# A change to a kernel

A Trainium2 kernel in raw Bass. Each change is traced through the code before it is run; then its result is given, and at the end why.

## The inputs

The reference program's inputs, by name, type and shape:

~~~text
x: float32 [4, 256, 128]
ctx_1024: float32 [4, 1601, 128]
L0_xattn_Wq: float32 [128, 128]
L0_xattn_bq: float32 [128]
L0_xattn_Wk: float32 [128, 128]
L0_xattn_bk: float32 [128]
L0_xattn_Wv: float32 [128, 128]
L0_xattn_bv: float32 [128]
L0_xattn_Wo: float32 [128, 128]
L0_xattn_bo: float32 [128]
L0_ffn_Wr: float32 [8, 128]
L0_ffn_W1: float32 [8, 128, 512]
L0_ffn_b1: float32 [8, 512]
L0_ffn_Wo: float32 [512, 128]
L0_ffn_bo: float32 [128]
L0_ffn_gamma: float32 [128]
L0_ffn_beta: float32 [128]
~~~

## The kernel

This version passes the check below. Parts that the changes do not touch are left out, as marked.

~~~python
from contextlib import ExitStack
import numpy as np
import concourse.bass as bass
from concourse import mybir
F32 = mybir.dt.float32
BF16 = mybir.dt.bfloat16
I32 = mybir.dt.int32
ALU = mybir.AluOpType
ACT = mybir.ActivationFunctionType
AX = mybir.AxisListType
P = 128
B, L, D = 4, 256, 128
NK = 1601
H, DH = 16, 8
TOPK = NK // 2
NI, NE = 512, 8
KC = 13
KR = NK - (KC - 1) * P
QT = L // P
G = 2 * QT
NG = B * H * QT // G
NT = B * H * QT
RING = 3
HR = 8
VD = DH + 1
PART = DH * 3
NSEG = 8
SEG = NK // NSEG
NV = 24
AIM = 8
LEAN = 0.2
SHIFT = 1.0
SLOPE = 1.0 / (2 * NK * 0.4)
STIFF0, STIFF1 = 400.0, 600.0
AIMED = float(NK - 2 * (TOPK - AIM))
XC = 2
XN = 7
XB = 3
BISECT = 48
BIG = 1e30
LOST = 1024.0
MOST = P * (int(LOST) + 1)
QSCALE = float(1.0 / np.sqrt(DH))
def build(nc, x, ctx, ctxT, WqT, bq, WkT, bk, WvT, bv, WoT, bo, WrT, W1, b1, Wf, bf, gamma, beta,
          ident_in, blocks_in, heads_in, ranks_in, firsts_in, adds_in, picks_in, out):
    with ExitStack() as es:
        def sb(name, shape, dt=F32):
            return es.enter_context(nc.sbuf_tensor(name, shape, dt))
        def sem(name):
            return es.enter_context(nc.semaphore(name))
        k_parts = nc.dram_tensor("k_parts", [B * H * PART, NK], BF16).ap()
        q_parts = [nc.dram_tensor(f"q_parts{g}", [B * H * PART, L], BF16).ap() for g in range(3)]
        tops = nc.dram_tensor("tops", [NG, P, G * 2], BF16).ap()
        SN, PN = RING * G * NK, KC * L
        arena = sb("arena", [P, SN + 2 * PN])
        S = arena[:, 0:SN]
        PT = [arena[:, SN + i * PN:SN + (i + 1) * PN].rearrange("p (c q) -> p c q", c=KC) for i in range(2)]
# ... lines 58 to 61 left out
        kst = kst_flat[:].rearrange("p (a k) -> p a k", a=HR)
        qst = sb("qst", [P, HR, L], BF16)
        V_all = sb("V_all", [P, KC, B * H * VD])
        parts = [sb(f"parts{i}", [P, L]) for i in range(2)]
        adds = sb("adds", [P, VD])
        heads_q = sb("heads_q", [P, NG * G * VD])
        cand = sb("cand", [P, G, NSEG * 8])
        top = sb("top", [P, G, NV])
        hit = sb("hit", [P, G, NV - 1])
        pick = sb("pick", [P, 2 * G, NV - 1])
        sums = sb("sums", [P, 2 * G])
        thr4, nxt = sums[:, 0:G], sums[:, G:2 * G]
        found = sb("found", [P, G])
        c_one4 = sb("c_one4", [P, G])
        rank = sb("rank", [P, G])
        seg8 = sb("seg8", [P, G])
        bad = sb("bad", [P, G])
        bad2 = sb("bad2", [P, G])
        badf = sb("badf", [1, 1])
        badi = sb("badi", [1, G + 1], I32)
        mx = sb("mx", [P, 2, G])
        shift = sb("shift", [P, NT])
        unit = sb("unit", [P, NT])
        nunit = sb("nunit", [P, NT])
        base = sb("base", [P, NT])
        trial = sb("trial", [P, NT])
        thr = sb("thr", [P, NT])
        nmax = sb("nmax", [P, NT])
        sgn = [sb(f"sgn{i}", [P, NT]) for i in range(2)]
        c_neg = sb("c_neg", [P, G])
        f_off, w_off, i_off = (sb(n, [P, G]) for n in ("f_off", "w_off", "i_off"))
        slope, goal = sb("slope", [P, G]), sb("goal", [P, G])
        f_at = sb("f_at", [P, G])
        f_lo, f_hi, f_u, gain = (sb(n, [P, QT]) for n in ("f_lo", "f_hi", "f_u", "gain"))
        top_w = sb("top_w", [P, G])
        top_hl = sb("top_hl", [P, G, 2], BF16)
        lo, hi, mid, cnt, keep, w0, w1, w2 = (sb(n, [P, 1]) for n in ("lo", "hi", "mid", "cnt", "keep", "w0", "w1", "w2"))
# ... lines 99 to 102 left out
        firsts = sb("firsts", [P, NE])
        ones = sb("ones", [P, 1])
        wo = sb("wo", [P, D])
        wr = sb("wr", [P, NE])
# ... lines 107 to 109 left out
        ps = es.enter_context(nc.psum_tensor("ps", [P, 8, 512], F32))
        psf = ps[:].rearrange("p a b -> p (a b)")
        used = [0]
        def carve(n, dt=F32):
            a = arena[:, used[0]:used[0] + n]
            used[0] += n
            if dt == BF16:
                a = a.bitcast(BF16)
            return a
        wq, wk, wv, bvb, blocks = (carve(D) for _ in range(5))
        cT = [carve(NK) for _ in range(2)]
# ... lines 121 to 145 left out
        T = QT * P
        def carve_from(slot):
            used[0] = slot * G * NK
        def each(n, m=B):
            return [carve(n) for _ in range(m)]
        def tiles(arr):
            return [a.rearrange("p (t d) -> p t d", t=QT) for a in arr]
        carve_from(2)
        xb = each(T)
# ... lines 155 to 172 left out
        def w1_at(e, c):
            return (V_all[:, e, c * P:c * P + P] if c < 3 else
                    V_all[:, NE + e // 3, e % 3 * P:e % 3 * P + P])
        kfree = kst_flat[:].bitcast(F32)
# ... lines 177 to 224 left out
        s_badr = sem("s_badr")
        s_badc = sem("s_badc")
        s_bad = sem("s_bad")
        s_sel = sem("s_sel")
# ... lines 229 to 258 left out
        s_oc = sem("s_oc")
        s_mk = sem("s_mk")
        s_xm = sem("s_xm")
        s_xu = sem("s_xu")
        s_gl = sem("s_gl")
        s_dn = sem("s_dn")
        s_ads = sem("s_ads")
        s_st2 = sem("s_st2")
        s_sd2 = sem("s_sd2")
        s_fin = sem("s_fin")
        s_out = sem("s_out")
        NW = 6
        NCONST = 9
        ps_parts = ps[:, 7, 0:L]
        ps_heads = ps[:, 7, L:L + QT * VD]
        def ps_x(x):
            return ps[:, 4 + x % XB, :]
        def ps_bad(g):
            return ps_x(g * 2 * XN)[0:1, 0:G]
        CHAIN = [0, 1, 2, 6]
        UP = [0, 0, 4, 0]
        def ps_chain(b):
            return ps[:, CHAIN[b], 0:T]
        def ps_up(b, c):
            return ps[:, UP[b] + c // 2, c % 2 * T:c % 2 * T + T]
        ps_down = ps[:, 7, 0:T]
        ps_mask = ps[:, 2, 0:T]
        def S_at(g, k, a=0, n=NK):
            at = (g % RING * G + k) * NK + a
            return S[:, at:at + n]
        def S_dyn(g, k):
            return S[:, bass.ds(k * NK + g % RING * G * NK, NK)]
        def col(t, n=1):
            return slice(t, t + n)
        def col_dyn(g, k):
            return bass.ds(k + g * G, 1)
        def stages(s):
            return [0 <= s - i < NG for i in range(5)] + [s + 1 < NG]
        block = es.enter_context(nc.Block())
        @block.sync
        def _(sp):
            def column(vec):
                return vec.rearrange("(p a) -> p a", a=1)
            full = (KC - 1) * P
            def stacked(n):
                if n >= HR:
                    sp.wait_ge(s_x, XN * (n - HR + 1))
                if n >= 1:
                    sp.wait_ge(s_stk, 96 * n)
                rows = slice(n * PART, (n + 1) * PART)
                for g in range(3):
                    at = slice(PART * g, PART * (g + 1))
                    sp.dma_start(kst[at, n % HR, :], k_parts[rows, :]).then_inc(s_stk, 16)
                    sp.dma_start(qst[at, n % HR, :], q_parts[g][rows, :]).then_inc(s_stk, 16)
            def highest(g):
                sp.wait_ge(s_tw, g + 1)
                sp.dma_start(tops[g], top_hl[:].rearrange("p k c -> p (k c)")).then_inc(s_tst, 16)
                sp.wait_ge(s_tst, 16 * (g + 1))
                if g >= 1:
                    sp.wait_ge(s_tld, 64 * g)
                for a in range(2):
                    for c in range(2):
                        sp.dma_start(qst[3 * PART + c:3 * PART + c + 1, (g * 2 + a) % HR, :].rearrange("o (t p) -> o t p", p=P),
                                     tops[g].rearrange("p (o k c) -> c o k p", o=1, c=2)[c, :, a * QT:(a + 1) * QT, :],
                                     allow_slow_non_contiguous=True).then_inc(s_tld, 16)
            def inputs(b):
                if b >= 2:
                    sp.wait_ge(s_m, b - 1)
                    sp.wait_ge(s_pxn, b - 1)
                i = b % 2
                sp.dma_start(cT[i], ctxT[b * D:b * D + D, :]).then_inc(s_pin[i], 16)
                sp.dma_start(xin[i], x[b * L:b * L + L, :].rearrange("(t p) d -> p t d", p=P)).then_inc(s_pin[i], 16)
                sp.dma_start(cx[i][:, 0:KC - 1, 0:D],
                             ctx[b * NK:b * NK + full, :].rearrange("(c p) d -> p c d", p=P)).then_inc(s_pin[i], 16)
                sp.dma_start(cx[i][0:KR, KC - 1, 0:D], ctx[b * NK + full:(b + 1) * NK, :]).then_inc(s_pin[i], 16)
# ... lines 334 to 366 left out
            def epilogue_loads(s):
                if s == NG - 1:
                    sp.wait_ge(s_av, NT // QT // B * (B - 1))
                    sp.dma_start(V_all[:, 0:NE, 0:3 * P], W1[:, :, 0:3 * P].rearrange("e d n -> d e n")).then_inc(s_ew, 16)
                    for e in range(0, NE, 3):
                        n = min(3, NE - e)
                        sp.dma_start(V_all[:, NE + e // 3, 0:n * P].rearrange("p (e n) -> p e n", e=n),
                                     W1[e:e + n, :, 3 * P:].rearrange("e d n -> d e n")).then_inc(s_ew, 16)
                if s == NG:
                    sp.wait_ge(s_msk, G * (NG - RING + 1))
                    for b in range(B):
                        sp.dma_start(xb[b].rearrange("p (n d) -> p n d", n=QT),
                                     x[b * T:b * T + T, :].rearrange("(n p) d -> p n d", p=P)).then_inc(s_ex, 16)
                    sp.dma_start(b1s[0:NE, :], b1).then_inc(s_ew, 16)
                    sp.wait_ge(s_x, 2 * XN * (NG - 2))
                    sp.dma_start(picks, picks_in).then_inc(s_epk, 16)
                if s == NG + 2:
                    sp.wait_ge(s_msk, NT)
                    for dst, src in ((bfb, bf), (gab, gamma), (beb, beta)):
                        sp.dma_start(dst, src.rearrange("(a d) -> a d", a=1).broadcast_to([P, D])).then_inc(s_late, 16)
                if s == NG + 1:
                    sp.wait_ge(s_msk, G * (NG - RING + 2))
                    sp.dma_start(wfs, Wf.rearrange("(c p) d -> p c d", p=P)).then_inc(s_ew, 16)
            for s in range(NG + 4):
                on = stages(s)
                if on[1]:
                    highest(s - 1)
                if on[5]:
                    stacked(2 * s + 2)
                    stacked(2 * s + 3)
                else:
                    epilogue_loads(s)
            for b in range(B):
                sp.wait_ge(s_fin, b + 1)
                sp.dma_start(out[b * T:b * T + T, :].rearrange("(n p) d -> p n d", p=P),
                             ey[b].rearrange("p (n d) -> p n d", n=QT)).then_inc(s_out, 16)
            sp.wait_ge(s_out, 16 * B)
        @block.gpsimd
        def _(pool):
            for i in range(2):
                pool.memset(cx[i][:, :, D:D + 1], 1.0)
            pool.memset(ones[:], 1.0)
            pool.memset(eps5[:], 1e-5)
            pool.memset(eps12[:], 1e-12)
            pool.memset(c_one4[:], 1.0)
            pool.memset(c_neg[:], -1.0)
            pool.memset(V_all[:].rearrange("p c (a d) -> p (c a) d", d=VD)[:, :, DH:VD], 1.0)
            pool.drain().then_inc(s_cset1, 1)
            pool.memset(kst_flat[64:P, :], 1.0)
            pool.drain().then_inc(s_cset, 1)
            def highest(g):
                c = col(g * G, G)
                pool.wait_ge(s_nm, g + 1)
                if g >= 1:
                    pool.wait_ge(s_tst, 16 * g)
                pool.tensor_tensor(top_w[:], nmax[:, c], shift[:, c], ALU.add)
                pool.drain()
                pool.tensor_copy(top_hl[:, :, 0], top_w[:])
                pool.drain()
                pool.tensor_tensor(top_hl[:, :, 1], top_w[:], top_hl[:, :, 0], ALU.subtract).then_inc(s_tw, 1)
            def weigh(f, stiff):
                pool.tensor_tensor(i_off[:], f, f, ALU.mult)
                pool.drain()
                pool.tensor_scalar(i_off[:], i_off[:], stiff, None, ALU.add)
                pool.drain()
                pool.tensor_tensor(i_off[:], i_off[:], c_neg[:], ALU.pow)
                pool.drain()
                pool.tensor_tensor(w_off[:], f, i_off[:], ALU.mult)
                pool.drain()
            def first_step(g, h):
                pool.wait_ge(s_cnt[0], G * g + (h + 1) * QT)
                for j in range(QT):
                    t = g * G + h * QT + j
                    pool.tensor_scalar(trial[:, col(t)], sgn[0][:, col(t)], nunit[:, col(t)], base[:, col(t)],
                                       ALU.mult, ALU.add).then_inc(s_thr[1], 1)
            def after_first(g):
                pool.tensor_scalar(f_off[:], sgn[0][:, col(g * G, G)], -1.0, AIMED, ALU.mult, ALU.add)
                pool.drain()
                weigh(f_off[:], STIFF0)
            def gains(f, h):
                for j in range(QT):
                    k = h * QT + j
                    pool.tensor_scalar(gain[:, col(j)], f[:, col(k)], w_off[:, col(k)], 1.0, ALU.mult, ALU.add)
            def second_step(g, h):
                pool.wait_ge(s_cnt[1], G * g + (h + 1) * QT)
                c, k = col(g * G + h * QT, QT), col(h * QT, QT)
                pool.tensor_scalar(f_at[:, k], sgn[1][:, c], -1.0, AIMED, ALU.mult, ALU.add)
                pool.drain()
                gains(f_at, h)
                pool.tensor_tensor(f_u[:], f_at[:, k], unit[:, c], ALU.mult)
                pool.drain()
                pool.tensor_scalar(gain[:], gain[:], 0.4, 2.2, ALU.max, ALU.min)
                pool.drain()
                for j in range(QT):
                    t = g * G + h * QT + j
                    pool.tensor_scalar(trial[:, col(t)], f_u[:, col(j)], gain[:, col(j)], trial[:, col(t)],
                                       ALU.mult, ALU.add).then_inc(s_thr[2], 1)
                pool.tensor_tensor(slope[:, k], gain[:], unit[:, c], ALU.mult)
                pool.drain()
            def after_second(g):
                pool.tensor_tensor(goal[:], trial[:, col(g * G, G)], unit[:, col(g * G, G)], ALU.add)
                weigh(f_at[:], STIFF1)
            def third_step(g, h):
                pool.wait_ge(s_cnt[2], G * g + (h + 1) * QT)
                c, k = col(g * G + h * QT, QT), col(h * QT, QT)
                pool.tensor_scalar(f_off[:, k], sgn[0][:, c], -1.0, AIMED, ALU.mult, ALU.add)
                pool.tensor_scalar(f_lo[:], sgn[0][:, c], LEAN - 1, AIMED * (1 - LEAN), ALU.mult, ALU.add)
                pool.tensor_scalar(f_hi[:], sgn[0][:, c], -1 - LEAN, AIMED * (1 + LEAN), ALU.mult, ALU.add)
                pool.drain()
                gains(f_off, h)
                for j in range(QT):
                    pool.tensor_scalar(f_u[:, col(j)], f_lo[:, col(j)], f_hi[:, col(j)], slope[:, col(h * QT + j)],
                                       ALU.max, ALU.mult)
                pool.drain()
                pool.tensor_scalar(gain[:], gain[:], 0.4, 2.2, ALU.max, ALU.min)
                pool.drain()
                for j in range(QT):
                    t = g * G + h * QT + j
                    pool.tensor_scalar(trial[:, col(t)], f_u[:, col(j)], gain[:, col(j)], goal[:, col(h * QT + j)],
                                       ALU.mult, ALU.add).then_inc(s_thr[3], 1)
            def settle(g):
                n = NV - 1
                pool.wait_ge(s_top, g + 1)
                pool.tensor_tensor(hit[:], ranks[:].unsqueeze(1).broadcast_to([P, G, n]),
                                   rank[:].unsqueeze(2).broadcast_to([P, G, n]), ALU.subtract)
                pool.tensor_tensor(bad2[:], top[:, :, 1], trial[:, col(g * G, G)], ALU.subtract)
                pool.drain()
                pool.tensor_scalar(hit[:], hit[:], 0.0, None, ALU.is_equal)
                pool.tensor_scalar(bad2[:], bad2[:], 0.0, None, ALU.is_lt)
                pool.drain()
                pool.tensor_tensor(pick[:, 0:G, :], hit[:], top[:, :, 0:n], ALU.mult)
                pool.tensor_tensor(pick[:, G:2 * G, :], hit[:], top[:, :, 1:n + 1], ALU.mult)
                pool.drain()
                while n > 3:
                    m = (n + 1) // 2
                    pool.tensor_tensor(pick[:, :, 0:n - m], pick[:, :, 0:n - m], pick[:, :, m:n], ALU.add)
                    pool.drain()
                    n = m
                pool.tensor_tensor(pick[:, :, 0], pick[:, :, 0], pick[:, :, 1], ALU.add)
                pool.drain()
                pool.tensor_tensor(sums[:], pick[:, :, 0], pick[:, :, 2], ALU.add)
                pool.drain()
                pool.tensor_tensor(bad[:], seg8[:], thr4, ALU.subtract)
                pool.tensor_scalar(found[:], thr4, 0.0, None, ALU.is_gt)
                pool.tensor_tensor(thr[:, col(g * G, G)], thr4, c_one4[:], ALU.mult)
                pool.tensor_tensor(nxt, nxt, thr4, ALU.subtract)
                pool.drain()
                pool.tensor_scalar(bad[:], bad[:], 0.0, None, ALU.is_lt)
                pool.tensor_scalar(nxt, nxt, 0.0, None, ALU.is_equal)
                pool.drain()
                pool.tensor_tensor(bad[:], bad[:], bad2[:], ALU.mult)
                pool.drain()
                pool.tensor_tensor(bad[:], bad[:], found[:], ALU.mult)
                pool.drain()
                pool.tensor_scalar(bad[:], bad[:], -LOST, LOST, ALU.mult, ALU.add)
                pool.drain()
                pool.tensor_tensor(bad[:], bad[:], nxt, ALU.add).then_inc(s_badr, 1)
            pool.wait_ge(s_st0, B)
            for s in range(NG + 4):
                on = stages(s)
                if on[1]:
                    first_step(s - 1, 0)
                    first_step(s - 1, 1)
                    after_first(s - 1)
                    highest(s - 1)
                if s == NG:
                    pool.wait_ge(s_ex, 16 * B)
                    for h in range(B):
                        pool.tensor_tensor(xb[h].rearrange("p (n d) -> p n d", n=QT),
                                           xb[h].rearrange("p (n d) -> p n d", n=QT),
                                           bob[:].unsqueeze(1).broadcast_to([P, QT, D]), ALU.add).then_inc(s_exb, 1)
                if on[1]:
                    second_step(s - 1, 0)
                    second_step(s - 1, 1)
                    after_second(s - 1)
                    third_step(s - 1, 0)
                    third_step(s - 1, 1)
                if on[2]:
                    settle(s - 2)
                if s == NG:
                    pool.wait_ge(s_epk, 16)
                    pool.tensor_copy(picks_b, picks).then_inc(s_epb, 1)
            pool.wait_ge(s_late, 48)
            for h in range(B):
                pool.wait_ge(s_xn, h + 1)
                for dst, src, vec in ((xnb, xn2, bfb), (x1b, x1, beb)):
                    pool.tensor_tensor(dst[h].rearrange("p (n d) -> p n d", n=QT),
                                       src[h].rearrange("p (n d) -> p n d", n=QT),
                                       vec.unsqueeze(1).broadcast_to([P, QT, D]), ALU.add).then_inc(s_ads, 1)
        @block.scalar
        def _(act):
            act.wait_ge(s_cset1, 1)
            act.wait_ge(s_w, 16 * NW)
            for b in range(B + 1):
                if b < B:
# ... lines 562 to 580 left out
            def count(g, r, k):
                t = g * G + k
                if r == 0:
                    if k == 0 and g >= 1:
                        act.wait_ge(s_cnt[3], G * g)
                    act.wait_ge(s_ev, t + 1)
                else:
                    act.wait_ge(s_thr[r], t + 1)
                act.activation(signs[:, k, :], S_at(g, k), ACT.Sign, bias=trial[:, col(t)], scale=-1.0,
                               accum_out=sgn[r % 2][:, col(t)]).then_inc(s_cnt[r], 1)
            def weights(g, i):
                x = g * 2 * XN + i
                h, j = i // XN, i % XN
                if j == 0 and g >= 1:
                    act.wait_ge(s_av, (g - 1) * 2 + h + 1)
                act.wait_ge(s_x, x + 1)
                n, m = (XC, P) if j < XN - 1 else (KC - XC * j, KR)
                act.activation(PT[h][0:m, XC * j:XC * j + n, :],
                               ps_x(x)[0:m, 0:n * L].rearrange("p (c q) -> p c q", c=n), ACT.Exp).then_inc(s_exp, 1)
            def copy_parts(g, h):
                n = g * 2 + h
                act.wait_ge(s_av, n + 1)
                if n >= 2:
                    act.wait_ge(s_cb, n - 1)
                act.activation(parts[h][:], ps_parts, ACT.Copy).then_inc(s_pt, 1)
            def heads_out(g, h):
                n = g * 2 + h
                act.wait_ge(s_cb, n + 1)
                act.activation(heads_q[:, n * QT * VD:(n + 1) * QT * VD], ps_heads, ACT.Copy).then_inc(s_ao, 1)
            def heads_back(h):
                act.wait_ge(s_hb, h + 1)
                act.activation(ecnT[h], ps_chain(h), ACT.Copy).then_inc(s_hc, 1)
            def deviation(h):
                act.wait_ge(s_st1, h + 1)
                act.activation(estd[h], eag[h][:, :, 1], ACT.Sqrt, bias=eps5[:]).then_inc(s_sd1, 1)
            def normed_T(h):
                act.wait_ge(s_xt, h + 1)
                act.activation(xnT2[h], ps_chain(h), ACT.Copy).then_inc(s_xc, 1)
            def choice_T(h):
                act.wait_ge(s_ot, h + 1)
                act.activation(oneT_b[h], ps_chain(h)[0:NE, :], ACT.Copy)
                act.activation(oneT[h], ps_chain(h)[0:NE, :], ACT.Copy).then_inc(s_oc, 1)
            def gelu(h):
                act.wait_ge(s_xu, NE * (h + 1))
                for c in range(NI // P):
                    act.activation(hT[h][:, c, :], ps_up(h, c), ACT.Gelu).then_inc(s_gl, 1)
            def last_deviation(h):
                act.wait_ge(s_st2, h + 1)
                act.activation(estd[h], eag[h][:, :, 1], ACT.Sqrt, bias=eps12[:]).then_inc(s_sd2, 1)
            def early_parts(s, k):
                for b in range(B - 1):
                    if (s, k) == (NG, 1):
                        heads_back(b)
                    if (s, k) == (NG, 2):
                        deviation(b)
                    if (s, k) == (NG, 3):
                        normed_T(b)
                    if (s, k) == (NG + 1, 0):
                        choice_T(b)
                if (s, k) == (NG + 3, 0):
                    gelu(0)
            for s in range(NG + 4):
                on = stages(s)
                def counts(r, h):
                    if on[1]:
                        for k in range(h * QT, h * QT + QT):
                            count(s - 1, r, k)
                def exps(first, last):
                    if on[3]:
                        for i in range(first, last):
                            weights(s - 3, i)
# ... lines 652 to 689 left out
        def _(pe):
            pe.wait_ge(s_w, 16 * NW)
            def values(b, first, last, done):
                if first == 0:
                    pe.wait_ge(s_pin[b % 2], 64 * (b // 2 + 1))
                    if b > 0:
                        pe.wait_ge(s_vbc, b)
                else:
                    pe.wait_ge(s_vac, b + 1)
                for c in range(first, last):
                    m = P if c < KC - 1 else KR
                    mm = pe.matmul(ps[0:m, 4 + (c - first) // 4, (c - first) % 4 * D:(c - first) % 4 * D + D],
                                   cT[b % 2][:, c * P:c * P + m], wv, start=True, stop=True)
                mm.then_inc(done, 1)
            def keys(b, first):
                if b > 0:
                    pe.wait_ge(s_kc, b)
                for c in range(first, first + 2):
                    n = min(512, NK - 512 * c)
                    mm = pe.matmul(ps[:, c, 0:n], wk, cT[b % 2][:, 512 * c:512 * c + n], start=True, stop=True)
                if first == 2:
                    mm.then_inc(s_k, 1)
            def moments_by_k(b):
                pe.wait_ge(s_mc, b + 1)
                pe.matmul(ps[:, 7, 0:D], gram[:, 0:D], wk, start=True, stop=True)
                pe.matmul(ps[0:1, 7, D:2 * D], gram[:, D:D + 1], wk, start=True, stop=True)
                pe.matmul(ps[:, 7, 2 * D:2 * D + 1], wk, gram[:, D:D + 1], start=True, stop=True).then_inc(s_mk2, 1)
            def covariance(b):
                pe.wait_ge(s_mk2c, b + 1)
                pe.matmul(ps[:, 7, 0:D], wk, t1, start=True, stop=False)
                pe.matmul(ps[:, 7, 0:D], krow[0:1, :], nkrow[0:1, :], start=False, stop=True).then_inc(s_cv, 1)
            def spread(b):
                pe.wait_ge(s_cvc, b + 1)
                pe.wait_ge(s_qp, b + 1)
                pe.matmul(ps[:, 6, 0:L], cov, qf[b % 2], start=True, stop=True).then_inc(s_z, 1)
            def variance(b):
                pe.wait_ge(s_zc, b + 1)
                for t in range(QT):
                    q = slice(t * P, t * P + P)
                    pe.matmul(ps[:, 7, t * 32:t * 32 + H], zq[:, q], heads1[:], start=True, stop=True)
                    mm = pe.matmul(ps[:, 7, t * 32 + H:t * 32 + 2 * H], qf[b % 2][:, q], mb, start=True, stop=True)
                mm.then_inc(s_vm, 1)
            def queries(b):
# ... lines 733 to 736 left out
                if b == 0:
                    pe.wait_ge(s_cset1, 1)
                else:
                    pe.wait_ge(s_vmc, b)
                for c in range(KC):
                    m = P if c < KC - 1 else KR
                    mm = pe.matmul(ps[:, 7, 0:D + 1], cx[b % 2][0:m, c, 0:D], cx[b % 2][0:m, c, :],
                                   start=(c == 0), stop=(c == KC - 1))
                mm.then_inc(s_m, 1)
                pe.wait_ge(s_pxc, b + 1)
                pe.matmul(ps[:, 6, 0:L], wq, xnT, start=True, stop=True).then_inc(s_q, 1)
            for b in range(B + 1):
                if b < B:
# ... lines 750 to 767 left out
            def weights(g, i):
                x = g * 2 * XN + i
                h, j = i // XN, i % XN
                n = g * 2 + h
                if i == 0:
# ... lines 773 to 777 left out
                for c in range(XC * j, min(XC * j + XC, KC)):
                    m = P if c < KC - 1 else KR
                    q = (c - XC * j) * L
                    pe.matmul(ps_x(x)[0:m, q:q + L], kst[0:3 * PART + 2, n % HR, c * P:c * P + m],
                              qst[0:3 * PART + 2, n % HR, :], start=True, stop=False)
                    for t in range(QT):
                        mm = pe.matmul(ps_x(x)[0:m, q + t * P:q + t * P + P], drop[h * QT + t][:, c * P:c * P + m],
                                       ident_b[:], start=False, stop=(t == QT - 1))
                mm.then_inc(s_x, 1)
            def values_of(g, h):
                n = g * 2 + h
                pe.wait_ge(s_exp, (n + 1) * XN)
                if n >= 1:
                    pe.wait_ge(s_ao, n)
                else:
                    pe.wait_ge(s_pz, 1)
                for c in range(KC):
                    m = P if c < KC - 1 else KR
                    at = c % 4 * 32
                    mm = pe.matmul(ps_parts[at:at + VD, :], V_all[0:m, c, n * VD:n * VD + VD], PT[h][0:m, c, :],
                                   start=(c < 4), stop=(c >= KC - 4))
                mm.then_inc(s_av, 1)
            def add_parts(g, h):
                n = g * 2 + h
                pe.wait_ge(s_pt, n + 1)
                for t in range(QT):
                    mm = pe.matmul(ps_heads[:, t * VD:t * VD + VD], parts[h][:, t * P:t * P + P], adds[:],
                                   start=True, stop=True)
                mm.then_inc(s_cb, 1)
            def marks(g):
                pe.wait_ge(s_badr, g + 1)
                if g >= 1:
                    pe.wait_ge(s_exp, g * 2 * XN - XB + 1)
                pe.matmul(ps_bad(g), ones[:], bad[:], start=True, stop=True).then_inc(s_badc, 1)
            def scores(s, k):
                t = s * G + k
                n = s * 2 + k // QT
                if k % QT == 0:
                    pe.wait_ge(s_stk, 96 * (n + 1))
                if t >= 1:
                    pe.wait_ge(s_ev, t)
                for a in range(0, NK, 512):
                    m = min(512, NK - a)
                    mm = pe.matmul(psf[:, a:a + m], qst[0:3 * PART, n % HR, k % QT * P:k % QT * P + P],
                                   kst[0:3 * PART, n % HR, a:a + m], start=True, stop=True)
                mm.then_inc(s_sc, 1)
            def heads_back(h):
                pe.wait_ge(s_hn, h + 1)
                if h == 3:
                    pe.wait_ge(s_exp, 2 * XN * NG)
                for t in range(QT):
                    mm = pe.transpose(ps_chain(h)[:, t * P:t * P + P], ecn[h][:, t * P:t * P + P], ident[:])
                mm.then_inc(s_hb, 1)
            def project(h):
                pe.wait_ge(s_hc, h + 1)
                for t in range(QT):
                    mm = pe.matmul(ps_chain(h)[:, t * P:t * P + P], ecnT[h][:, t * P:t * P + P], wo[:],
                                   start=True, stop=True)
                mm.then_inc(s_wo, 1)
            def normed_T(h):
                pe.wait_ge(s_xn, h + 1)
                for t in range(QT):
                    mm = pe.transpose(ps_chain(h)[:, t * P:t * P + P], xn2[h][:, t * P:t * P + P], ident[:])
                mm.then_inc(s_xt, 1)
            def route(h):
                pe.wait_ge(s_xc, h + 1)
                for t in range(QT):
                    mm = pe.matmul(ps_chain(h)[:, t * NE:t * NE + NE], xnT2[h][:, t * P:t * P + P], wr[:],
                                   start=True, stop=True)
                mm.then_inc(s_rt, 1)
            def choice_T(h):
                pe.wait_ge(s_one, h + 1)
                for t in range(QT):
                    mm = pe.transpose(ps_chain(h)[0:NE, t * P:t * P + P], eone[h][:, t, :], ident[:])
                mm.then_inc(s_ot, 1)
            def mask(h, e):
                if h + e == 0:
                    pe.wait_ge(s_epb, 1)
                if e == 0:
                    pe.wait_ge(s_oc, max(h + 1, 3))
                if h + e > 0:
                    pe.wait_ge(s_xm, h * NE + e)
                pe.matmul(ps_mask, picks_b[:, e * P:e * P + P], oneT_b[h], start=True, stop=True).then_inc(s_mk, 1)
            def up(h, e):
                if e == 0:
# ... lines 863 to 866 left out
                    if h == 2:
                        pe.wait_ge(s_exp, 2 * XN * NG)
                    if h == 3:
                        pe.wait_ge(s_gl, 2 * NI // P)
# ... lines 871 to 880 left out
            def down(h):
                pe.wait_ge(s_gl, NI // P * (h + 1))
                if h == 0:
                    pe.wait_ge(s_ao, 2 * NG)
                else:
                    pe.wait_ge(s_st2, h)
                for t in range(QT):
                    for c in range(NI // P):
                        mm = pe.matmul(ps_down[:, t * P:t * P + P], hT[h][:, c, t * P:t * P + P], wfs[:, c, :],
                                       start=(c == 0), stop=(c == NI // P - 1))
                mm.then_inc(s_dn, 1)
            def early_parts(s, k):
                for b in range(B - 1):
                    if (s, k) == (NG, 0):
                        heads_back(b)
                    if (s, k) == (NG, 1):
                        project(b)
                    if (s, k) == (NG, 2):
                        normed_T(b)
                    if (s, k) == (NG, 3):
                        route(b)
                if (s, k) == (NG + 1, 0):
                    for b in range(B - 1):
                        choice_T(b)
                if s == NG + 1 and k > 0:
                    up(0, k - 1)
                if s == NG + 2:
                    up(0, 3 + k)
                if (s, k) == (NG + 3, 0):
                    up(0, 7)
            scores(0, 0)
            for s in range(NG + 4):
                on = stages(s)
                def exps(first, last):
                    if on[3]:
                        for i in range(first, last):
                            weights(s - 3, i)
                if on[4]:
                    values_of(s - 4, 1)
                if on[4]:
                    add_parts(s - 4, 1)
                if on[3]:
                    marks(s - 3)
                exps(0, 3)
                if on[0]:
                    scores(s, 1)
                exps(3, 6)
                if s >= NG:
                    early_parts(s, 0)
                if on[0]:
                    scores(s, 2)
                exps(6, 9)
                if s >= NG:
                    early_parts(s, 1)
                if on[3]:
                    values_of(s - 3, 0)
                if on[0]:
                    scores(s, 3)
                exps(9, 12)
                if on[3]:
                    add_parts(s - 3, 0)
                if s >= NG:
                    early_parts(s, 2)
                exps(12, 14)
                if on[5]:
                    scores(s + 1, 0)
                if s >= NG:
                    early_parts(s, 3)
            down(0)
            up(1, 0)
            heads_back(3)
            up(1, 1)
            project(3)
            up(1, 2)
            up(1, 3)
            normed_T(3)
# ... lines 957 to 969 left out
        def _(dve):
            dve.wait_ge(s_cset1, 1)
            def x_statistics(b):
                dve.wait_ge(s_pin[b % 2], 64 * (b // 2 + 1))
                for t in range(QT):
                    dve.bn_stats(stats[:, t, :], xin[b % 2][:, t, :])
                dve.drain()
                for t in range(QT):
                    ins = dve.bn_aggr(agg[:, t, :], stats[:, t, :])
                ins.then_inc(s_pst, 1)
            def norm_x(b):
                dve.wait_ge(s_psd, b + 1)
                dve.reciprocal(rstd, rstd)
                dve.drain()
                for t in range(QT):
                    ins = dve.tensor_scalar(xn[:, t, :], xin[b % 2][:, t, :], agg[:, t, 0:1], rstd[:, t:t + 1],
                                            ALU.subtract, ALU.mult)
                ins.then_inc(s_pxn, 1)
# ... lines 988 to 1000 left out
            def copy_moments_by_k(b):
                dve.wait_ge(s_mk2, b + 1)
                dve.tensor_copy(t1, ps[:, 7, 0:D])
                dve.tensor_copy(krow[0:1, :], ps[0:1, 7, D:2 * D])
                dve.tensor_scalar(nkrow[0:1, :], ps[0:1, 7, D:2 * D], -1.0, None, ALU.mult)
                dve.tensor_tensor(kb, ps[:, 7, 2 * D:2 * D + 1], bkc[:], ALU.add)
                dve.drain()
                dve.tensor_scalar(mb, heads1[:], kb, None, ALU.mult).then_inc(s_mk2c, 1)
            def mask_covariance(b):
                dve.wait_ge(s_cv, b + 1)
                dve.tensor_tensor(cov, ps[:, 7, 0:D], blocks, ALU.mult).then_inc(s_cvc, 1)
            def copy_spread(b):
                dve.wait_ge(s_z, b + 1)
                dve.tensor_tensor(zq, ps[:, 6, 0:L], qf[b % 2], ALU.mult).then_inc(s_zc, 1)
            def copy_variance(b):
                dve.wait_ge(s_vm, b + 1)
                st = ps[:, 7, 0:QT * 32].rearrange("p (t s) -> p t s", t=QT)
                dve.tensor_copy(mean, st[:, :, H:2 * H])
                dve.tensor_scalar(var, st[:, :, 0:H], 0.0, None, ALU.max).then_inc(s_vmc, 1)
            def search_starts(b):
                dve.wait_ge(s_sg, b + 1)
                c = bass.ds(b * H * QT, H * QT)
                by_t = lambda arr: arr[:, c].rearrange("p (h t) -> p t h", t=QT)
                dve.tensor_scalar(by_t(unit), sig, SLOPE, None, ALU.mult)
                dve.tensor_scalar(by_t(nunit), sig, -SLOPE, None, ALU.mult)
                dve.tensor_scalar(by_t(base), sig, SHIFT + SLOPE * AIMED, None, ALU.mult)
                dve.tensor_scalar(by_t(trial), sig, SHIFT, None, ALU.mult)
                dve.scalar_tensor_tensor(by_t(shift), sig, SHIFT, mean, ALU.mult, ALU.subtract).then_inc(s_st0, 1)
            def key_residual(b, i):
                if i == 0:
                    dve.wait_ge(s_kc, b + 1)
                    dve.tensor_tensor(kres, kf[b % 2], kp[b % 2][0], ALU.subtract).then_inc(s_kr, 1)
                else:
                    dve.wait_ge(s_k1, b + 1)
                    dve.tensor_tensor(kp[b % 2][2], kres, kp[b % 2][1], ALU.subtract).then_inc(s_kp, 1)
            def query_parts(b):
                dve.wait_ge(s_m, b + 1)
                dve.tensor_scalar(gram, ps[:, 7, 0:D + 1], 1.0 / NK, None, ALU.mult).then_inc(s_mc, 1)
                dve.wait_ge(s_q, b + 1)
                if b >= 2:
# ... lines 1041 to 1081 left out
            def select(g, k):
                t = g * G + k
                dve.wait_ge(s_cnt[3], t + 1)
                sc = S_at(g, k)
                dve.scalar_tensor_tensor(y[k % 2][:], sc, trial[:, col(t)], sc, ALU.is_le, ALU.mult)
            def candidates(k):
                dve.drain()
                for i in range(NSEG):
                    e = (i + 1) * SEG if i < NSEG - 1 else NK
                    dve.max(cand[:, k, 8 * i:8 * i + 8], y[k % 2][:, i * SEG:e])
# ... lines 1092 to 1107 left out
            def bisect(g, k):
# ... lines 1109 to 1120 left out
                with dve.Fori(0, BISECT):
                    dve.tensor_tensor(mid[:], lo[:], hi[:], ALU.add)
                    dve.drain()
                    dve.tensor_scalar(mid[:], mid[:], 0.5, None, ALU.mult)
                    dve.drain()
                    dve.tensor_scalar(y[0][:], sc, mid[:], None, ALU.is_ge, ALU.add, accum_out=cnt[:])
                    dve.drain()
                    dve.tensor_scalar(keep[:], cnt[:], TOPK - 0.5, None, ALU.is_ge)
                    dve.drain()
                    dve.tensor_scalar(w0[:], keep[:], 1.0, BIG, ALU.subtract, ALU.mult)
# ... lines 1131 to 1140 left out
            def break_tie(g, k, above, under):
                sc = S_dyn(g, k)
                dve.tensor_scalar(y[0][:], sc, hi[:], None, above, ALU.add, accum_out=cnt[:])
                dve.drain()
                dve.tensor_scalar(keep[:], cnt[:], -1.0, float(TOPK), ALU.mult, ALU.add)
# ... lines 1146 to 1158 left out
            def by_tile(a):
                return a.rearrange("p (n d) -> p n d", d=D)
            def divide(h):
                a = h * H * QT
                dve.drain()
                dve.wait_ge(s_ao, 2 * NG // B * (h + 1))
                hq = heads_q[:, a * VD:(a + H * QT) * VD].rearrange("p (a t d) -> p t a d", t=QT, d=VD)
                dve.reciprocal(rz[h].rearrange("p (t a) -> p t a", t=QT), hq[:, :, :, DH])
                dve.drain()
                for t in range(QT):
                    ins = dve.tensor_tensor(ecn[h][:, t * P:t * P + P].rearrange("p (a d) -> p a d", d=DH),
                                            hq[:, t, :, 0:DH],
                                            rz[h][:, t * H:t * H + H].unsqueeze(2).broadcast_to([P, H, DH]), ALU.mult)
                ins.then_inc(s_hn, 1)
            def statistics(src, h):
                for t in range(QT):
                    dve.bn_stats(est[h][:, t, :], src[h][:, t * P:t * P + P])
                dve.drain()
                for t in range(QT):
                    ins = dve.bn_aggr(eag[h][:, t, :], est[h][:, t, :])
                return ins
            def residual(h):
                dve.wait_ge(s_exb, h + 1)
                dve.wait_ge(s_wo, h + 1)
                dve.tensor_tensor(x1[h], ps_chain(h), xb[h], ALU.add)
                dve.drain()
                statistics(x1, h).then_inc(s_st1, 1)
            def norm(h):
                dve.wait_ge(s_sd1, h + 1)
                dve.reciprocal(estd[h], estd[h])
                dve.drain()
                for t in range(QT):
                    q = slice(t * P, t * P + P)
                    ins = dve.tensor_scalar(xn2[h][:, q], x1[h][:, q], eag[h][:, t, 0:1], estd[h][:, t:t + 1],
                                            ALU.subtract, ALU.mult)
                ins.then_inc(s_xn, 1)
            def choose(h):
                logits = ps_chain(h)[:, 0:QT * NE].rearrange("p (t e) -> p t e", e=NE)
                top1 = emx[h].unsqueeze(2).broadcast_to([P, QT, NE])
                dve.wait_ge(s_rt, h + 1)
                dve.tensor_reduce(emx[h], logits, AX.X, ALU.max)
                dve.drain()
                dve.tensor_tensor(elog[h], logits, top1, ALU.is_equal)
                dve.drain()
                dve.tensor_tensor(elog[h], elog[h], firsts[:].unsqueeze(1).broadcast_to([P, QT, NE]), ALU.mult)
                dve.drain()
                dve.tensor_reduce(emx[h], elog[h], AX.X, ALU.max)
                dve.drain()
                dve.tensor_tensor(eone[h], elog[h], top1, ALU.is_equal).then_inc(s_one, 1)
            def tokens(h, e):
                if h * NE + e >= 2:
                    dve.wait_ge(s_xu, h * NE + e - 1)
                dve.wait_ge(s_mk, h * NE + e + 1)
                dve.wait_ge(s_xc, h + 1)
                dve.tensor_tensor(xm[e % 2][:, 0:T], ps_mask, xnT2[h], ALU.mult).then_inc(s_xm, 1)
            def add_up(h):
                dve.wait_ge(s_ads, 2 * h + 2)
                dve.wait_ge(s_dn, h + 1)
                dve.tensor_tensor(ey[h], ps_down, xnb[h], ALU.add)
                dve.drain()
                statistics(ey, h).then_inc(s_st2, 1)
# ... lines 1220 to 1233 left out
            def early_parts(s, k):
                for b in range(B - 1):
                    if (s, k) == (NG, 0):
                        divide(b)
                    if (s, k) == (NG, 1):
                        residual(b)
                    if (s, k) == (NG, 2):
                        norm(b)
                    if (s, k) == (NG + 1, 0):
                        choose(b)
                if s == NG + 1 and k > 0:
                    tokens(0, k - 1)
                if s == NG + 2:
                    tokens(0, 3 + k)
                if (s, k) == (NG + 3, 0):
                    tokens(0, 7)
            def evict(s, k):
                t = s * G + k
                if s >= RING:
                    dve.wait_ge(s_msk, t - RING * G + 1)
                dve.wait_ge(s_sc, t + 1)
                dve.tensor_scalar(S_at(s, k), psf[:, 0:NK], shift[:, col(t)], None,
                                  ALU.add, ALU.max, accum_out=mx[:, s % 2, col(k)]).then_inc(s_ev, 1)
            def highest(s):
                dve.drain()
                dve.tensor_scalar(nmax[:, col(s * G, G)], mx[:, s % 2, :], -1.0, None, ALU.mult).then_inc(s_nm, 1)
            def verify(g):
                dve.wait_ge(s_badc, g + 1)
                dve.tensor_copy(badi[:, 0:G], ps_bad(g))
                dve.tensor_reduce(badf[:], ps_bad(g), AX.X, ALU.add)
                dve.drain()
                dve.tensor_copy(badi[:, G:G + 1], badf[:])
                dve.drain()
                rows = dve.value_load(badi[0:1, G:G + 1], min_val=0, max_val=G * MOST)
                with dve.If(rows > 0):
                    with dve.Fori(0, G) as k:
                        mine = dve.value_load(badi[0:1, bass.ds(k, 1)], min_val=0, max_val=MOST)
                        with dve.If(mine >= int(LOST)):
                            bisect(g, k)
                            break_tie(g, k, ALU.is_ge, ALU.is_lt)
                        with dve.Else():
                            with dve.If(mine > 0):
                                dve.tensor_copy(lo[:], thr[:, col_dyn(g, k)])
                                dve.tensor_copy(hi[:], thr[:, col_dyn(g, k)])
                                dve.drain()
                                break_tie(g, k, ALU.is_gt, ALU.is_le)
            def mask(g, k):
                if g >= 1:
                    dve.wait_ge(s_x, (2 * (g - 1) + k // QT + 1) * XN)
                dve.tensor_scalar(drop[k][:], S_at(g, k), thr[:, col(g * G + k)], -BIG,
                                  ALU.is_lt, ALU.mult).then_inc(s_msk, 1)
            for s in range(NG + 4):
# ... lines 1286 to 1318 left out
                if on[0]:
                    evict(s, 3)
                    highest(s)
                if s >= NG:
                    early_parts(s, 3)
# ... lines 1324 to 1346 left out
def kernel(**inputs):
# ... lines 1348 to 1352 left out
    arrays = {
# ... lines 1354 to 1363 left out
        "ident": np.eye(P, dtype=np.float32),
        "blocks": (head_of[:, None] == head_of[None, :]).astype(np.float32),
        "heads": (head_of[:, None] == np.arange(H)[None, :]).astype(np.float32),
        "ranks": np.tile(np.arange(1, NV, dtype=np.float32), (P, 1)),
        "firsts": np.tile(np.arange(NE, 0, -1, dtype=np.float32), (P, 1)),
        "adds": np.tile(np.eye(32, VD, dtype=np.float32), (4, 1)),
# ... lines 1370 to 1372 left out
    for name in arrays:
        arrays[name] = np.ascontiguousarray(arrays[name])
        args.append(nc.dram_tensor(f"in_{name}", arrays[name].shape, F32, kind="ExternalInput").ap())
    args.append(nc.dram_tensor("out", (B * L, D), F32, kind="ExternalOutput").ap())
    build(nc, *args)
    r = run(nc, [{f"in_{k}": v for k, v in arrays.items()}], core_ids=[0])
    return r.results[0]["out"].reshape(B, L, D)
~~~

## The check

Each version is built for the chip and then run in the instruction-level simulator with its race detector on. The run must end, and the outputs must be finite and agree with the reference within bounds. A version can fail by a data race, a semaphore race, a deadlock, NaN or inf, wrong values, a read of memory that it has not written, or a refusal by the build. The simulator fills memory that was never written with NaN and refuses most reads of bytes that still belong to an earlier tile.

## Change 1, to the kernel above

~~~diff
--- before.py
+++ after.py
@@ -77,7 +77,6 @@
         seg8 = sb("seg8", [P, G])
         bad = sb("bad", [P, G])
         bad2 = sb("bad2", [P, G])
-        badf = sb("badf", [1, 1])
         badi = sb("badi", [1, G + 1], I32)
         mx = sb("mx", [P, 2, G])
         shift = sb("shift", [P, NT])
@@ -274,7 +273,7 @@
         def ps_x(x):
             return ps[:, 4 + x % XB, :]
         def ps_bad(g):
-            return ps_x(g * 2 * XN)[0:1, 0:G]
+            return ps_x(g * 2 * XN)[0:1, 0:G + 1]
         CHAIN = [0, 1, 2, 6]
         UP = [0, 0, 4, 0]
         def ps_chain(b):
@@ -389,12 +388,12 @@
                     sp.dma_start(wfs, Wf.rearrange("(c p) d -> p c d", p=P)).then_inc(s_ew, 16)
             for s in range(NG + 4):
                 on = stages(s)
-                if on[1]:
-                    highest(s - 1)
                 if on[5]:
                     stacked(2 * s + 2)
                     stacked(2 * s + 3)
-                else:
+                if on[1]:
+                    highest(s - 1)
+                if not on[5]:
                     epilogue_loads(s)
             for b in range(B):
                 sp.wait_ge(s_fin, b + 1)
@@ -424,14 +423,15 @@
                 pool.tensor_copy(top_hl[:, :, 0], top_w[:])
                 pool.drain()
                 pool.tensor_tensor(top_hl[:, :, 1], top_w[:], top_hl[:, :, 0], ALU.subtract).then_inc(s_tw, 1)
-            def weigh(f, stiff):
-                pool.tensor_tensor(i_off[:], f, f, ALU.mult)
-                pool.drain()
-                pool.tensor_scalar(i_off[:], i_off[:], stiff, None, ALU.add)
-                pool.drain()
-                pool.tensor_tensor(i_off[:], i_off[:], c_neg[:], ALU.pow)
-                pool.drain()
-                pool.tensor_tensor(w_off[:], f, i_off[:], ALU.mult)
+            def weigh(f, stiff, h):
+                k = col(h * QT, QT)
+                pool.tensor_tensor(i_off[:, k], f[:, k], f[:, k], ALU.mult)
+                pool.drain()
+                pool.tensor_scalar(i_off[:, k], i_off[:, k], stiff, None, ALU.add)
+                pool.drain()
+                pool.tensor_tensor(i_off[:, k], i_off[:, k], c_neg[:, k], ALU.pow)
+                pool.drain()
+                pool.tensor_tensor(w_off[:, k], f[:, k], i_off[:, k], ALU.mult)
                 pool.drain()
             def first_step(g, h):
                 pool.wait_ge(s_cnt[0], G * g + (h + 1) * QT)
@@ -439,10 +439,11 @@
                     t = g * G + h * QT + j
                     pool.tensor_scalar(trial[:, col(t)], sgn[0][:, col(t)], nunit[:, col(t)], base[:, col(t)],
                                        ALU.mult, ALU.add).then_inc(s_thr[1], 1)
-            def after_first(g):
-                pool.tensor_scalar(f_off[:], sgn[0][:, col(g * G, G)], -1.0, AIMED, ALU.mult, ALU.add)
-                pool.drain()
-                weigh(f_off[:], STIFF0)
+            def after_first(g, h):
+                k = col(h * QT, QT)
+                pool.tensor_scalar(f_off[:, k], sgn[0][:, col(g * G + h * QT, QT)], -1.0, AIMED, ALU.mult, ALU.add)
+                pool.drain()
+                weigh(f_off, STIFF0, h)
             def gains(f, h):
                 for j in range(QT):
                     k = h * QT + j
@@ -463,9 +464,10 @@
                                        ALU.mult, ALU.add).then_inc(s_thr[2], 1)
                 pool.tensor_tensor(slope[:, k], gain[:], unit[:, c], ALU.mult)
                 pool.drain()
-            def after_second(g):
-                pool.tensor_tensor(goal[:], trial[:, col(g * G, G)], unit[:, col(g * G, G)], ALU.add)
-                weigh(f_at[:], STIFF1)
+            def after_second(g, h):
+                c, k = col(g * G + h * QT, QT), col(h * QT, QT)
+                pool.tensor_tensor(goal[:, k], trial[:, c], unit[:, c], ALU.add)
+                weigh(f_at, STIFF1, h)
             def third_step(g, h):
                 pool.wait_ge(s_cnt[2], G * g + (h + 1) * QT)
                 c, k = col(g * G + h * QT, QT), col(h * QT, QT)
@@ -525,10 +527,9 @@
             for s in range(NG + 4):
                 on = stages(s)
                 if on[1]:
-                    first_step(s - 1, 0)
-                    first_step(s - 1, 1)
-                    after_first(s - 1)
-                    highest(s - 1)
+                    for h in range(2):
+                        first_step(s - 1, h)
+                        after_first(s - 1, h)
                 if s == NG:
                     pool.wait_ge(s_ex, 16 * B)
                     for h in range(B):
@@ -538,9 +539,10 @@
                 if on[1]:
                     second_step(s - 1, 0)
                     second_step(s - 1, 1)
-                    after_second(s - 1)
-                    third_step(s - 1, 0)
-                    third_step(s - 1, 1)
+                    for h in range(2):
+                        after_second(s - 1, h)
+                        third_step(s - 1, h)
+                    highest(s - 1)
                 if on[2]:
                     settle(s - 2)
                 if s == NG:
@@ -808,7 +810,10 @@
                 pe.wait_ge(s_badr, g + 1)
                 if g >= 1:
                     pe.wait_ge(s_exp, g * 2 * XN - XB + 1)
-                pe.matmul(ps_bad(g), ones[:], bad[:], start=True, stop=True).then_inc(s_badc, 1)
+                pe.matmul(ps_bad(g)[:, 0:G], ones[:], bad[:], start=True, stop=True)
+                for k in range(G):
+                    mm = pe.matmul(ps_bad(g)[:, G:G + 1], ones[:], bad[:, k:k + 1], start=(k == 0), stop=(k == G - 1))
+                mm.then_inc(s_badc, 1)
             def scores(s, k):
                 t = s * G + k
                 n = s * 2 + k // QT
@@ -932,10 +937,10 @@
                 exps(6, 9)
                 if s >= NG:
                     early_parts(s, 1)
+                if on[0]:
+                    scores(s, 3)
                 if on[3]:
                     values_of(s - 3, 0)
-                if on[0]:
-                    scores(s, 3)
                 exps(9, 12)
                 if on[3]:
                     add_parts(s - 3, 0)
@@ -1259,10 +1264,7 @@
                 dve.tensor_scalar(nmax[:, col(s * G, G)], mx[:, s % 2, :], -1.0, None, ALU.mult).then_inc(s_nm, 1)
             def verify(g):
                 dve.wait_ge(s_badc, g + 1)
-                dve.tensor_copy(badi[:, 0:G], ps_bad(g))
-                dve.tensor_reduce(badf[:], ps_bad(g), AX.X, ALU.add)
-                dve.drain()
-                dve.tensor_copy(badi[:, G:G + 1], badf[:])
+                dve.tensor_copy(badi[:], ps_bad(g))
                 dve.drain()
                 rows = dve.value_load(badi[0:1, G:G + 1], min_val=0, max_val=G * MOST)
                 with dve.If(rows > 0):
~~~

### Trace

1. The diff in order.
   - `badf` is dropped.
   - `ps_bad(g)` widens from `0:G` to `0:G + 1` on partition 0 of bank 4 + x % 3.
   - Sync: `highest(s - 1)` moves behind `stacked(2s+2)`, `stacked(2s+3)`; `epilogue_loads(s)` stays last.
   - Pool: `weigh`, `after_first`, `after_second` take a half `h` and work on columns h*2..h*2+1 of `i_off`, `w_off`, `f_off`, `goal`, `f_at`.
   - Pool: `highest(s - 1)` (waits `s_nm`, `s_tst`; increments `s_tw`) moves from behind `after_first` to behind `third_step`.
   - PE `marks`: one matmul into columns 0:4, then four accumulating ones into column 4, with `s_badc` on the last.
   - PE: `scores(s, 3)` moves ahead of `values_of(s - 3, 0)`.
   - DVE `verify`: one copy of five columns into `badi`; the reduce is gone.

2. Constants: B*H*QT = 4*16*2 = 128 = NT, G = 4, NG = 32. PART = 24, so rows 72 and 73 of `qst` hold the tops.

3. Marks. Does the second group's start damage columns 0:4? The Trainium skill, in "PSUM — Partial Sum Buffer", says a first matmul clears only the written bits over the bank and quadrant, not the data. Columns 0:4 are finished and never accumulated again. Column 4 gets k=0 as overwrite and k=1..3 as additions with the bit set. Each operand is legal: `ones` [128,1], `bad[:, k:k+1]` [128,1], output [1,1] fp32. Matmuls complete in order, so `s_badc` on the last covers all five, and one increment per group keeps `s_badc, g + 1` correct. The values are small integers, at most 4*128*1025 = 524800, exact in fp32.

4. Verify. `badi` is [1,5] and `ps_bad(g)` is [1,5]; one copy writes everything later read by `value_load`, and a drain follows. Does any reader of `badf` remain in the printed lines? None does. The bank is next written by `weights(g, 0)`; its first wait is among the left-out lines (weights), but its accesses are to the same bank as before, and the DVE read still precedes `mask` on the DVE. The printed lines show no new exposure.

5. Overwriting `bad`: `settle(g+1)` waits `s_top`, whose increment is left out. PE's read of `bad` still ends before `s_badc`, and DVE's wait on that count is unchanged, so the moved work adds no weaker signal.

6. Pool halves. Round g, h=0: `first_step` waits `s_cnt[0]` >= 4g+2, and `after_first(g,0)` reads `sgn[0]` columns 4g, 4g+1, covered by that count. ACT overwrites `sgn[0]` in round 2 only after `s_thr[2]`, which comes from `second_step`, later on the pool behind drains. h=1 waits 4g+4 and touches columns 2,3. `after_second(g,0)` reads `trial` columns 4g, 4g+1, written by `second_step(g,0)` and followed by drains. `third_step(g,0)` then reads `goal[:,0:2]` and `w_off[:,0:2]` behind the drains in `weigh`. `after_second(g,1)` touches only columns 2,3, and `f_at[:,2:4]` comes from `second_step(g,1)`. The shared `gain` and `f_u` are read last by `third_step(g,0)` and rewritten in `third_step(g,1)` after the drains of `weigh`. These places close.

7. PE order. `scores(s,3)` needs `s_ev` >= 4s+3, which the DVE gives from `evict(s,2)`. Could that eviction need `values_of(s-3,0)`? It waits `s_msk` >= 4s+2-12+1 = 4(s-3)+3, thus `mask(s-3,2)`, which waits `s_x` >= (2(s-4)+2)*7, all of the previous group's weights. That is already complete. ACT's `copy_parts` wait on `s_av` is placed in left-out lines, and its queue order relative to count work cannot be fully seen; nothing printed makes a cycle.

8. Sync in the steady state, s=10. `stacked(23)` waits `s_x` >= 7*16 = 112, all of group 7's weights, which PE issues in step 10. Those need tops of group 7, loaded in sync step 8. `highest(9)` then waits `s_tw` >= 10, given by the pool at its step 10 after `third_step(9,1)`. The pool's `highest(9)` waits `s_tst` >= 144, given by sync's `highest(8)` in step 9. All sources lie in the same or an earlier step with no loop. Rows 72,73 of slot (18+a)%8 were last read for stacks 10 and 11 (group 5), already covered by the s_x wait of 112. First trips: s=0 has no `highest`; s=1 waits `s_tw` >= 1 and no `s_tst` on the pool. Closed.

9. Last trips. For s=31, `on[5]` is false: `highest(30)`, then the `V_all` reload. For s=32=NG, `on[1]` is true since 0 <= 31 < 32. Sync runs `highest(31)`, whose first line is `sp.wait_ge(s_tw, g + 1)`, that is 32. Only afterwards does `epilogue_loads(32)` issue the four `xb[b]` loads with `.then_inc(s_ex, 16)`.

10. Pool at s=32. It runs both halves of `first_step(31, h)` and `after_first(31, h)`, then `if s == NG: pool.wait_ge(s_ex, 16 * B)`, that is 64. `second_step`, `third_step` and `highest(31)` stand behind that wait. Can `s_tw` reach 32 otherwise? Its one increment in the printed lines is in pool `highest`, once per group; steps 1..31 give groups 0..30, so it stands at 31. Can `s_ex` reach 64 without sync? Its printed increments are the four of `epilogue_loads(32)`, behind the sync wait. Formerly pool's `highest(31)` stood before the `s_ex` wait and broke the ring. Now sync waits for pool's 32nd `s_tw` and pool waits for sync's `s_ex`.

11. The remaining engines cannot free either: ACT round 2 of group 31 starves on `s_thr[2]` and DVE's `select(31, ...)` on `s_cnt[3]`. The cycle depends on no timing. Nothing found earlier in the run is a race or bad value; the unseen lines hold the only unresolved placements. The forecast is a hang at step 32, with sync at `s_tw` >= 32 and the pool at `s_ex` >= 64.

Verdict before the run: it deadlocks (chance of passing: 3 in 100).

### Result

The version deadlocked.

~~~text
DeadlockException: Deadlock detected!
simulate(): machine quiescent with 28 timeline(s) still parked — deadlock:
  core 0 I-12882: parked on SemWait { wait: SyncWait { sync_type: semaphore, id: 155, ant_name: Some("s_exp"), wait_mode: sem_ge_imm, wait_value: Some(410), wait_reg: None }, receive_overhead_ns: 29 }
  core 0 I-21073: parked on SemWait { wait: SyncWait { sync_type: semaphore, id: 169, ant_name: Some("s_exb"), wait_mode: sem_ge_imm, wait_value: Some(1), wait_reg: None }, receive_overhead_ns: 11 }
  core 0 I-5279: parked on SemWait { wait: SyncWait { sync_type: semaphore, id: 165, ant_name: Some("s_ex"), wait_mode: sem_ge_imm, wait_value: Some(64), wait_reg: None }, receive_overhead_ns: 35 }
[cut]
~~~

## Trying a fix

Steps 9 and 10 hold. I-5279 is the pool at `s_ex` >= 64; I-21073 fits `residual(0)` at `s_exb` >= 1, starved behind it. `s_exp` >= 410 is likely PE behind stalled ACT. The message is cut before sync. Sync must issue `epilogue_loads(32)` before `highest(31)`.

~~~diff
--- before.py
+++ after.py
@@ -392,8 +392,8 @@
                     stacked(2 * s + 2)
                     stacked(2 * s + 3)
+                else:
+                    epilogue_loads(s)
                 if on[1]:
                     highest(s - 1)
-                if not on[5]:
-                    epilogue_loads(s)
             for b in range(B):
                 sp.wait_ge(s_fin, b + 1)
~~~

The `xb` loads now need only `s_msk` >= 120, from the masks of group 29, so `s_ex` reaches 64 and the pool goes on to its 32nd `s_tw`. The later `s_x` >= 420 needs group 29's weights, whose tops sync loaded at step 30. No count changes. The tops of group 31 arrive later, but are needed only at step 34. The left-out placement of `b1s` and the unseen final steps remain the risk. Chance of passing: 88 in 100.

The patched version passed the check.

The run confirms that the cycle is gone and that nothing behind it fails in the simulator; the patched version was not run on a chip. The patch cures the fault. It also adds an order that the ring did not call for: `highest(31)` now follows the waits of `epilogue_loads(32)`, `s_x` >= 420 included, while the `xb` loads alone would release the Pool. "Sync must issue `epilogue_loads(32)` before `highest(31)`" is too strong for this ring: moving Pool's `s_ex` block behind its `highest(s - 1)` would break it too. That move holds `s_exb` back until `third_step(31, 1)` is done, and whether another ring then forms through `residual` and `deviation` rests on the left-out order of the Vector and Scalar queues. The `s_exp` reading was a guess at left-out lines.

## Why change 1 failed

Queues that run in order and wait on each other in a ring cannot move. Here the order of the waits is read from the code. Before the change, Pool's `highest(31)` stood ahead of its `s_ex` wait, so sync got its count without its own loads. The Trainium skill's "Debugging Trainium Hangs" names unsatisfiable semaphore waits as a cause of hangs, so a chip would hang too (not run).

The trace in hindsight. The forecast of a hang was right, and steps 9 and 10 decided it. Their counts hold on recount.

Step 11 is false in "DVE's `select(31, ...)` on `s_cnt[3]`": the message shows a wait for `s_exb` 1, which in the printed code only `residual` makes, so the Vector queue stopped there. Its order at that step is left out. ACT's stop at `s_thr[2]` is not in the printed message.

Steps 4, 5 and 7 rested partly on left-out lines. The patched version keeps the `marks`, `verify`, half-column and `scores(s, 3)` changes, which settles for the simulator the doubts in steps 3 to 7. The steady sync order of step 8 is kept too; only for s = 31 and 32 does `epilogue_loads` now come before `highest`.

To carry over. When a block that signals another queue is moved past a conditional wait, run the one iteration where the condition holds and check whether the awaited queue first needs that signal, directly or through other queues. The steady-state trips here are free of the cycle; only s == NG closes it.
